# A change to a kernel

A Trainium2 kernel in raw Bass. Each change is traced through the code before it is run; then its result is given, and at the end why.

## The inputs

From the reference program:

~~~python
kernel_name = 'mk_macaron_d1_jaxref_r8_38d75e'
_drawn_inputs = setup_inputs
def setup_inputs(seed: int=0):
    np.random.seed(seed)
    _w = jnp.asarray
    def _L0_attn_setup():
        import jax, jax.numpy as jnp
        import numpy as np
        D_MODEL = 128
        Q_HEADS = 16
        KV_HEADS = 4
        HEAD_DIM = D_MODEL // Q_HEADS
        KV_DIM = HEAD_DIM * KV_HEADS
        GROUPS = Q_HEADS // KV_HEADS
        LN_EPS = 1e-05
        NEG_INF = -10000000000.0
        key = jax.random.key(seed)
        ks = jax.random.split(key, 6)
        b, n = (2, 256)
        def xavier(k, fan_in, fan_out):
            limit = np.sqrt(6.0 / (fan_in + fan_out)).astype(np.float32)
            return jax.random.uniform(k, (fan_in, fan_out), jnp.float32, -limit, limit)
        return {'x': jax.random.normal(ks[0], (b, n, D_MODEL), jnp.float32), 'Wq': xavier(ks[1], D_MODEL, D_MODEL), 'bq': jnp.zeros((D_MODEL,), jnp.float32), 'Wk': xavier(ks[2], D_MODEL, KV_DIM), 'bk': jnp.zeros((KV_DIM,), jnp.float32), 'Wv': xavier(ks[3], D_MODEL, KV_DIM), 'bv': jnp.zeros((KV_DIM,), jnp.float32), 'ln_g': jnp.ones((D_MODEL,), jnp.float32), 'ln_b': jnp.zeros((D_MODEL,), jnp.float32), 'Wo': xavier(ks[4], D_MODEL, D_MODEL), 'bo': jnp.zeros((D_MODEL,), jnp.float32)}
    _L0_attn_in = _L0_attn_setup()
    def _L0_ffn_setup():
        import jax, jax.numpy as jnp
        import numpy as np
        DIM = 128
        HIDDEN = 384
        SCALE = 1.0 / 127.0
        def _dequant(w_int, dtype):
            return w_int.astype(dtype) * jnp.asarray(SCALE, dtype)
        key = jax.random.key(seed)
        k_x, k_g, k_u, k_d = jax.random.split(key, 4)
        x = jax.random.normal(k_x, (4, 256, DIM), dtype=jnp.float32)
        w_gate = jax.random.randint(k_g, (HIDDEN, DIM), -127, 128, dtype=jnp.int32)
        w_up = jax.random.randint(k_u, (HIDDEN, DIM), -127, 128, dtype=jnp.int32)
        w_down = jax.random.randint(k_d, (DIM, HIDDEN), -127, 128, dtype=jnp.int32)
        return {'x': x, 'w_gate': w_gate, 'w_up': w_up, 'w_down': w_down}
    _L0_ffn_in = _L0_ffn_setup()
    _d = {'L0_attn_x': _L0_attn_in['x'], 'L0_attn_Wq': _L0_attn_in['Wq'], 'L0_attn_bq': _L0_attn_in['bq'], 'L0_attn_Wk': _L0_attn_in['Wk'], 'L0_attn_bk': _L0_attn_in['bk'], 'L0_attn_Wv': _L0_attn_in['Wv'], 'L0_attn_bv': _L0_attn_in['bv'], 'L0_attn_ln_g': _L0_attn_in['ln_g'], 'L0_attn_ln_b': _L0_attn_in['ln_b'], 'L0_attn_Wo': _L0_attn_in['Wo'], 'L0_attn_bo': _L0_attn_in['bo'], 'L0_ffn_w_gate': _L0_ffn_in['w_gate'], 'L0_ffn_w_up': _L0_ffn_in['w_up'], 'L0_ffn_w_down': _L0_ffn_in['w_down']}
    _x0 = _d['L0_attn_x']
    _d['L0_attn_x'] = jax.random.normal(jax.random.fold_in(jax.random.key(seed), 1), (8, 512, 128), dtype=_x0.dtype)
    del _x0
    return _d
def setup_inputs(seed=0):
    import zlib
    import numpy as np
    out = dict(_drawn_inputs(seed))
    spreads = {'L0_attn_bq': (0.0, 0.8),
     'L0_attn_bk': (0.0, 0.8),
     'L0_attn_bv': (0.0, 0.8),
     'L0_attn_ln_g': (1.0, 0.6),
     'L0_attn_ln_b': (0.0, 0.8),
     'L0_attn_bo': (0.0, 0.8)}
    factors = {'L0_attn_Wq': 8.0, 'L0_attn_Wk': 8.0, 'L0_attn_Wv': 8.0, 'L0_attn_Wo': 7.215}
    for name, (base, spread) in spreads.items():
        noise = np.random.default_rng([zlib.crc32(name.encode()), seed]).standard_normal(out[name].shape)
        drawn = base * np.exp(spread * noise) if base else spread * noise
        out[name] = jnp.asarray(drawn.astype(out[name].dtype))
    for name, factor in factors.items():
        out[name] = (out[name] * factor).astype(out[name].dtype)
    return out
~~~

## The kernel

This version passes the check below. Parts that the changes do not touch are left out, as marked.

~~~python
from contextlib import ExitStack
import numpy as np
import concourse.bass as bass
from concourse import mybir
F32 = mybir.dt.float32
F16 = mybir.dt.float16
BF16 = mybir.dt.bfloat16
I32 = mybir.dt.int32
ALU = mybir.AluOpType
ACT = mybir.ActivationFunctionType
AX = mybir.AxisListType
P = 128
ENTRIES, TOKENS, D = 8, 512, 128
TILES = TOKENS // P
G, H, HD = 4, 4, 8
KB = 32
BLOCKS = TOKENS // KB
CHUNKS = 3
HIDDEN = CHUNKS * P
EPS = 1e-5
WSCALE = 2.0 ** -7
QSCALE = float(HD) ** -0.5
TANH_SCALE = 0.5 * 128.0 / 127.0
FFN_SCALE = 0.25 * (128.0 / 127.0) ** 3
MASKED = -1e30
PROBS_RING = 8
ADDED = 9
PACK = {}
_at = 0
for _name, _n in (("wqkv", G * P + 2 * P), ("wo", D), ("ln_b", P), ("bo", D),
                  ("bq", G), ("bk", 1), ("bv", 1), ("ln_g", 1), ("ident", P), ("mask_s", P), ("mask_t", P),
                  ("eye", KB), ("block", H * HD), ("low_q", 1), ("low_k", 1), ("neg_half", TILES), ("eps", TILES), ("zero", 1)):
# ... lines 33 to 90 stand in the diff
        return self.before[stage] * per + k
# ... lines 92 to 102 stand in the diff
def macaron(nc, x, packed, wgu, wd, out):
    x_v = x.rearrange("e (i p) d -> e p i d", p=P)
    out_v = out.rearrange("e (i p) d -> e p i d", p=P)
    with ExitStack() as ctx:
        def sb(name, shape, dt=F32):
            return ctx.enter_context(nc.sbuf_tensor(name, [P] + shape, dt))
        def sem(name):
            return ctx.enter_context(nc.semaphore(name))
        params = sb("params", [PACKED])
        def par(name):
            a, z = PACK[name]
            return params[:, a:z]
        wgu_i = sb("wgu_i", [2 * HIDDEN], I32)
        wd_i = sb("wd_i", [HIDDEN], I32)
        wgu_s = sb("wgu_s", [2 * HIDDEN], F16)
        wd_s = sb("wd_s", [HIDDEN], F16)
        NQKV = G * P + 2 * P
        w_hi = sb("w_hi", [NQKV], F16)
        w_lo = sb("w_lo", [NQKV], F16)
        wo_g = sb("wo_g", [D])
        wo_hi = sb("wo_hi", [D], F16)
        wo_lo = sb("wo_lo", [D], F16)
        bo_all = sb("bo_all", [D])
        bq_s = sb("bq_s", [G])
        mask_s = sb("mask_s_b", [P], BF16)
        mask_t = sb("mask_t_b", [P], BF16)
        eye = sb("eye_b", [KB], BF16)
        ident = par("ident")
# ... lines 131 to 137 stand in the diff
        for name in ("ln1", "ln2", "inner", "ln3"):
            ln[name] = dict(
                bn=sb(f"{name}_bn", [TILES, 6]), mv=sb(f"{name}_mv", [TILES, 2]), rstd=sb(f"{name}_rstd", [TILES]),
                var=sb(f"{name}_var", [TILES]), s_var=sem(f"{name}_var_eps"),
                xn=sb(f"{name}_xn", [TILES, D]), hi=sb(f"{name}_hi", [TOKENS], F16), lo=sb(f"{name}_lo", [TOKENS], F16),
                s_bn=sem(f"{name}_tile_stats"), s_mv=sem(f"{name}_moments"), s_rstd=sem(f"{name}_rstd_ready"),
                s_xn=sem(f"{name}_normalised"), s_hi=sem(f"{name}_high_part"))
        gate = sb("gate", [1])
        attended = sb("attended", [TILES, D])
        ln["ln1"]["src"], ln["ln2"]["src"], ln["inner"]["src"], ln["ln3"]["src"] = x_in, x_front, attended, x_att
        ffn = {}
        for st in "FB":
            ffn[st] = dict(
                th=sb(f"{st}_th", [CHUNKS, TOKENS]), a=sb(f"{st}_a", [CHUNKS, TOKENS]), h=sb(f"{st}_h", [CHUNKS, TOKENS]),
                hi=sb(f"{st}_hhi", [CHUNKS, TOKENS], F16), lo=sb(f"{st}_hlo", [CHUNKS, TOKENS], F16),
# ... lines 153 to 163 stand in the diff
        probs = sb("probs", [PROBS_RING, G, TOKENS])
        prob_sum = sb("prob_sum", [G, TOKENS])
        num_t = sb("num_t", [TOKENS])
        den_t = sb("den_t", [TOKENS])
# ... lines 168 to 174 stand in the diff
        weights_ready, wo_scaled, w_high, bias_product = sem("weights_ready"), sem("wo_scaled"), sem("w_high"), sem("bias_product")
        k_cleared = sem("k_diag_cleared")
        filled = [sem(f"work{s}_filled") for s in range(WORK)]
        drained = [sem(f"work{s}_drained") for s in range(WORK)]
        q_high, q_done, k_done, k_placed = sem("q_high"), sem("q_rows_ready"), sem("k_rows_ready"), sem("k_diag_ready")
        v_done = sem("v_diag_ready")
        m_high, m_split, m_turn, m_in_rows = sem("m_high"), sem("m_split"), sem("m_turned_ready"), sem("m_in_q_rows")
        st_filled, exp_done, mix_done, sum_done = sem("st_filled"), sem("exp_done"), sem("mix_done"), sem("prob_sum_done")
        num_out = sem("num_out")
        x_mid_done = sem("x_mid_done")
# ... lines 185 to 196 stand in the diff
        def wait_drained(eng, st, use):
            eng.wait_ge(drained[SLOT[use]], st.work(use))
        def wait_filled(eng, st, use):
            eng.wait_ge(filled[SLOT[use]], st.work(use))
        @block.sync
        def _(sp):
            sp.dma_start(x_in[:, :, :], x_v[0]).then_inc(x_loaded, 16)
            sp.dma_start(params[:, :], packed).then_inc(params_loaded, 16)
# ... lines 205 to 221 stand in the diff
                    sp.dma_start(out_v[bass.ds(st.b - 1, 1)].rearrange("a p i d -> p (a i) d"), y[:, :, :]
                                 ).then_inc(y_free, 16)
            run(sp, piece)
            sp.wait_ge(y_free, 16 + 16 * ENTRIES)
        @block.tensor
        def _(pe):
            mm = nc.tensor.matmul
            pe.wait_ge(params_loaded, 16)
            mm(mix[:, 0:D], par("ln_b"), par("wo"), start=True, stop=True).then_inc(bias_product, 1)
            pe.wait_ge(weights_ready, SETUP)
            pe.wait_ge(k_cleared, 1)
            def begin(st, use):
                wait_for(pe, drained[SLOT[use]], st.work(use) - 1)
                return bank(use)
            def turn_tiles(st, use, src):
                ps = begin(st, use)
                for i in range(TILES):
                    last = nc.tensor.transpose(ps[:, P * i:P * i + P], src[:, P * i:P * i + P], ident)
                last.then_inc(filled[SLOT[use]], 1)
            def three_passes(ps, w_a, w_b, x_a, x_b, start):
                mm(ps, w_a, x_a, start=start, stop=False, skip_group_check=True)
                mm(ps, w_a, x_b, start=False, stop=False, skip_group_check=True)
                return mm(ps, w_b, x_a, start=False, stop=True, skip_group_check=True)
            def piece(st, stage, what, k):
                uses = work_uses((stage, what, k))
                if what in ("keys", "queries", "values"):
                    x2 = ln["ln2"]
                    a = {"keys": WK, "queries": P * k, "values": WV}[what]
                    if what == "keys":
                        s = SLOT[("F", "turn", "ln2", 0)]
                        pe.wait_ge(drained[s], st.work_before(s))
                    ps = begin(st, uses[0])
                    three_passes(ps, w_hi[:, a:a + P], w_lo[:, a:a + P], x2["hi"][:, :], x2["lo"][:, :], True
                                 ).then_inc(filled[SLOT[uses[0]]], 1)
                elif what == "scores":
# ... lines 257 to 296 stand in the diff
                    pe.wait_ge(sum_done, st.upto("B", ADDED, ADDED))
                    ps = begin(st, uses[0])
                    for g in range(G):
                        mm(ps[KB * g:KB * g + KB, :], par("block"), prob_sum[:, g, :], start=True, stop=False,
                           skip_group_check=True)
                    for u in range(ADDED, BLOCKS):
                        for g in range(G):
                            last = mm(ps[KB * g:KB * g + KB, KB * u:TOKENS], par("block"),
                                      probs[:, u % PROBS_RING, g, 0:TOKENS - KB * u], start=False, stop=(u == BLOCKS - 1),
                                      skip_group_check=True)
                    last.then_inc(filled[SLOT[uses[0]]], 1)
                elif what == "turn_out":
                    pe.wait_ge(num_out, st.upto("B", 1, 1))
                    turn_tiles(st, uses[0], num_t)
                    wait_drained(pe, st, ("B", "sums", 0, 0))
                    turn_tiles(st, uses[1], den_t)
                elif what == "turn":
                    L = ln[k]
                    pe.wait_ge(L["s_xn"], st.upto(stage, 1, 1))
                    turn_tiles(st, uses[0], L["xn"][:, :, :].rearrange("p i d -> p (i d)"))
                elif what == "hidden":
                    L, F = ln["ln1" if stage == "F" else "ln3"], ffn[stage]
                    if k == 0:
                        wait_low(st, "ln1" if stage == "F" else "ln3")
                    for j in range(2):
                        ps = begin(st, uses[j])
                        w = wgu_s[:, HIDDEN * j + P * k:HIDDEN * j + P * k + P]
                        mm(ps, w, L["hi"][:, :], start=True, stop=False)
                        mm(ps, w, L["lo"][:, :], start=False, stop=True).then_inc(filled[SLOT[uses[j]]], 1)
                elif what == "down":
                    F = ffn[stage]
                    pe.wait_ge(F["s_lo"], st.upto(stage, CHUNKS, CHUNKS))
                    ps = begin(st, uses[0])
                    for i in range(TILES):
                        for c in range(CHUNKS):
                            for part in ("hi", "lo"):
                                first, stop = (i == 0 and c == 0 and part == "hi"), (c == CHUNKS - 1 and part == "lo")
                                last = mm(ps[:, P * i:P * i + P], F[part][:, c, P * i:P * i + P], wd_s[:, P * c:P * c + P],
                                          start=first, stop=stop, skip_group_check=True)
                    last.then_inc(filled[SLOT[uses[0]]], 1)
                elif what == "out_proj":
                    L = ln["inner"]
                    wait_low(st, "inner")
                    ps = begin(st, uses[0])
                    for i in range(TILES):
                        o, t = ps[:, P * i:P * i + P], slice(P * i, P * i + P)
                        mm(o, L["hi"][:, t], wo_hi[:, :], start=(i == 0), stop=False, skip_group_check=True)
                        mm(o, L["hi"][:, t], wo_lo[:, :], start=False, stop=False, skip_group_check=True)
                        last = mm(o, L["lo"][:, t], wo_hi[:, :], start=False, stop=True, skip_group_check=True)
                    last.then_inc(filled[SLOT[uses[0]]], 1)
            def wait_low(st, name):
                wait_drained(pe, st, ("F" if name == "ln1" else "B", "turn", name, 0))
            run(pe, piece)
        @block.scalar
        def _(act):
            activate = nc.scalar.activation
            act.wait_ge(weights_ready, SETUP)
            def piece(st, stage, what, k):
                uses = work_uses((stage, what, k))
# ... lines 356 to 368 stand in the diff
                             ).then_inc(drained[SLOT[uses[0]]], 1)
                elif what == "values":
                    wait_filled(act, st, uses[0])
# ... lines 372 to 386 stand in the diff
                    nc.scalar.copy(num_t[:, :], mix[:, :]).then_inc(num_out, 1)
                    wait_filled(act, st, uses[0])
                    nc.scalar.copy(den_t[:, :], bank(uses[0])).then_inc(drained[SLOT[uses[0]]], 1)
                elif what == "turn":
                    wait_filled(act, st, uses[0])
                    nc.scalar.copy(ln[k]["hi"][:, :], bank(uses[0])).then_inc(ln[k]["s_hi"], 1)
                elif what == "hidden":
# ... lines 394 to 400 stand in the diff
        def _(dve):
            v = nc.vector
            dve.wait_ge(params_loaded, 16)
            v.tensor_copy(w_hi[:, :], par("wqkv")).then_inc(w_high, 1)
            v.tensor_scalar(wo_g[:, :], par("wo"), par("ln_g"), None, ALU.mult).then_inc(wo_scaled, 1)
            v.tensor_copy(mask_s[:, :], par("mask_s")).then_inc(weights_ready, 1)
            v.tensor_copy(mask_t[:, :], par("mask_t")).then_inc(weights_ready, 1)
            v.tensor_copy(eye[:, :], par("eye")).then_inc(weights_ready, 1)
            v.tensor_scalar(bq_s[:, :], par("bq"), QSCALE, None, ALU.mult).then_inc(weights_ready, 1)
            dve.wait_ge(w_high, 1)
            v.tensor_tensor(w_lo[:, :], par("wqkv"), w_hi[:, :], ALU.subtract).then_inc(weights_ready, 1)
            dve.wait_ge(wo_scaled, 1)
            v.tensor_copy(wo_hi[:, :], wo_g[:, :]).then_inc(w_high, 1)
            dve.wait_ge(w_high, 2)
            v.tensor_tensor(wo_lo[:, :], wo_g[:, :], wo_hi[:, :], ALU.subtract).then_inc(weights_ready, 1)
            dve.wait_ge(bias_product, 1)
            v.tensor_tensor(bo_all[:, :], mix[:, 0:D], par("bo"), ALU.add).then_inc(weights_ready, 1)
            dve.wait_ge(ints_loaded, 32)
            v.tensor_scalar(wgu_s[:, :], wgu_i[:, :], WSCALE, None, ALU.mult).then_inc(weights_ready, 1)
            v.tensor_scalar(wd_s[:, :], wd_i[:, :], WSCALE, None, ALU.mult).then_inc(weights_ready, 1)
            dve.wait_ge(weights_ready, SETUP)
            dve.wait_ge(k_cleared, 1)
            def piece(st, stage, what, k):
                uses = work_uses((stage, what, k))
                if what in ("keys", "queries"):
# ... lines 426 to 444 stand in the diff
                    wait_filled(dve, st, uses[0])
                    v.tensor_reduce(m_all[:, t // 8, heads[0]:heads[0] + nh, t % 8],
                                    bank(uses[0])[:, 0:n * nh].rearrange("p (j n) -> p j n", n=n), AX.X, ALU.max
# ... lines 448 to 465 stand in the diff
                                 ).then_inc(drained[SLOT[uses[1]]], 1)
                    wait_drained(dve, st, uses[1])
                    v.tensor_tensor(attended[:, :, :].rearrange("p i (c d) -> p (i c) d", d=HD),
                                    bank(uses[0]).rearrange("p (c d) -> p c d", d=HD),
                                    rden[:, :].unsqueeze(2).to_broadcast([P, TILES * G * H, HD]), ALU.mult
                                    ).then_inc(drained[SLOT[uses[0]]], 1)
                elif what == "stats":
                    L = ln[k]
                    if k == "ln1":
                        dve.wait_ge(x_loaded, st.upto("F", 16, 16))
                    else:
                        wait_drained(dve, st, {"ln2": ("F", "down", 0, 0), "inner": ("B", "turn_out", 0, 0),
                                               "ln3": ("B", "out_proj", 0, 0)}[k])
                    for i in range(TILES):
                        v.bn_stats(L["bn"][:, i, :], L["src"][:, i, :]).then_inc(L["s_bn"], 1)
                    dve.wait_ge(L["s_bn"], st.upto(stage, TILES, TILES))
                    v.memset(gate[:, :], 0.0)
                    for i in range(TILES):
                        v.bn_aggr(L["mv"][:, i, :], L["bn"][:, i, :]).then_inc(L["s_mv"], 1)
                elif what == "norm":
                    L = ln[k]
                    dve.wait_ge(L["s_rstd"], st.upto(stage, 1, 1))
                    for i in range(TILES):
                        last = v.tensor_scalar(L["xn"][:, i, :], L["src"][:, i, :], L["mv"][:, i, 0:1], L["rstd"][:, i:i + 1],
                                               ALU.subtract, ALU.mult)
                    last.then_inc(L["s_xn"], 1)
                elif what == "turn":
                    L = ln[k]
# ... lines 494 to 500 stand in the diff
                                           op0=ALU.add, op1=ALU.mult).then_inc(drained[SLOT[uses[0]]], 1)
                    wait_filled(dve, st, uses[1])
                    wait_drained(dve, st, uses[0])
                    v.tensor_tensor(F["h"][:, k, :], F["a"][:, k, :], bank(uses[1]), ALU.mult
                                    ).then_inc(drained[SLOT[uses[1]]], 1)
                elif what == "down":
# ... lines 507 to 535 stand in the diff
                            wait_filled(pool, st, ("B", "sums", 0, 0))
                        g_.tensor_tensor(prob_sum[:, :, 0:KB], e[:, :, 0:KB],
                                         par("zero").unsqueeze(2).to_broadcast([P, G, KB]), ALU.add).then_inc(sum_done, 1)
# ... lines 539 to 545 stand in the diff
                    L = ln[k]
                    pool.wait_ge(L["s_mv"], st.upto(stage, TILES, TILES))
# ... lines 548 to 554 stand in the diff
            run(pool, piece)
    return nc
def layout(inputs):
    f = {n[len("L0_attn_"):]: np.asarray(a) for n, a in inputs.items() if n.startswith("L0_attn_")}
    one = np.float32
    def rows(w, keep):
        o = np.zeros(w.shape[:-2] + (H, 4, HD), one)
        for slot in range(3):
            o[..., slot, :] = w
        return o.reshape(keep + (-1,))
    wq, wk = rows(f["Wq"].reshape(D, G, H, HD), (D,)), rows(f["Wk"].reshape(D, H, HD), (D,))
    bq = rows(f["bq"].reshape(G, H, HD), (G,)).T
    wv, bv = np.zeros((D, H, H, HD), one), np.zeros((H, H, HD), one)
    for h in range(H):
        wv[:, h, h], bv[h, h] = f["Wv"][:, HD * h:HD * h + HD], f["bv"][HD * h:HD * h + HD]
    bk = rows(f["bk"].reshape(H, HD), ())
    bk = bk.reshape(H, 4, HD)
    bk[:, 3, 0:2] = -1.0
    row = np.arange(P)
    slot = (row // HD) % 4
    a, k = np.arange(P)[:, None], np.arange(P)[None, :] % KB
    cols = {
        "wqkv": np.concatenate([wq, wk, wv.reshape(D, P)], 1), "wo": f["Wo"], "ln_b": np.repeat(f["ln_b"][:, None], P, 1),
# ... lines 578 to 593 left out
def kernel(**inputs):
# ... lines 595 to 598 left out
    for name, a in zip(("x", "packed", "wgu", "wd"), layout(inputs)):
        arrays[name] = a
        args.append(nc.dram_tensor(name, a.shape, mybir.dt.from_np(a.dtype), kind="ExternalInput").ap())
# ... lines 602 to 605 left out
~~~

## The check

Each version is built for the chip and then run in the instruction-level simulator with its race detector on. The run must end, and the outputs must be finite and agree with the reference within bounds. A version can fail by a data race, a semaphore race, a deadlock, NaN or inf, wrong values, a read of memory that it has not written, or a refusal by the build. The simulator fills memory that was never written with NaN and refuses most reads of bytes that still belong to an earlier tile.

## Change 1, to the kernel above

~~~diff
--- before.py
+++ after.py
@@ -33,58 +33,70 @@
     PACK[_name] = (_at, _at + _n)
     _at += _n
 PACKED = _at
-def timeline():
-    items = [("A", "keys", 0)] + [("A", "queries", g) for g in range(G)]
-    items += [("B", "sums", 0), ("A", "values", 0)]
-    back = [("turn_out", 0), ("stats", "inner"), ("norm", "inner"), ("turn", "inner"), ("out_proj", 0),
-            ("stats", "ln3"), ("norm", "ln3"), ("turn", "ln3"),
-            ("hidden", 0), ("hidden", 1), ("hidden", 2), ("down", 0)]
-    at = dict(zip((3, 5, 7, 9, 12, 14, 17, 19, 22, 25, 28, 32), back))
-    for s, (t, heads) in enumerate(SCORE_TILES):
-        items.append(("A", "scores", s))
-        if s in at:
-            items.append(("B",) + at[s])
-        if s == 20:
-            items.append(("A", "carry", 0))
-        if s + 1 == FIRST_HALF:
-            items.append(("A", "maxima", 0))
-    items.append(("A", "maxima", 1))
-    front = [("stats", "ln1"), ("norm", "ln1"), ("turn", "ln1"), ("hidden", 0), ("hidden", 1),
-             ("hidden", 2), ("down", 0), ("stats", "ln2"), ("norm", "ln2"), ("turn", "ln2")]
-    at = dict(zip((-1, 0, 1, 2, 3, 4, 6, 8, 9, 11), front))
-    items.append(("F",) + at[-1])
-    for u in range(BLOCKS):
-        items.append(("A", "probs", u))
-        if u:
-            items.append(("A", "mix", u - 1))
-        if u in at:
-            items.append(("F",) + at[u])
-    items.append(("A", "mix", BLOCKS - 1))
-    return items
 SCORE_TILES = [(t, tuple(range(h, h + n))) for t in range(BLOCKS)
                for n in ((4 if t < 4 else 2 if t < 8 else 1),) for h in range(0, H, n)]
 FIRST_HALF = sum(t < BLOCKS // 2 for t, _ in SCORE_TILES)
+def spread(stage, pieces, start, end, cost=None):
+    cost = cost or [1] * len(pieces)
+    total, at, placed = sum(cost), 0, []
+    for piece, c in zip(pieces, cost):
+        placed.append((start + (end - start) * at / total, (stage,) + piece))
+        at += c
+    return placed
+def timeline():
+    placed = spread("S", [("keys", 0)] + [("queries", g) for g in range(G)] + [("values", 0)], *AT_PROJECTIONS)
+    scores = spread("S", [("scores", s) for s in range(len(SCORE_TILES))], *AT_SCORES,
+                    [KB * (t + 1) * len(heads) + 130 for t, heads in SCORE_TILES])
+    placed += scores
+    placed += [(scores[FIRST_HALF][0] - 1e-6, ("S", "maxima", 0)), (AT_SCORES[1], ("S", "maxima", 1))]
+    probs = spread("P", [("probs", u) for u in range(BLOCKS)], *AT_PROBS,
+                   [TOKENS - KB * u + 60 for u in range(BLOCKS)])
+    placed += probs
+    places = [at for at, _ in probs] + [AT_PROBS[1]] * 2
+    placed += [(places[u + 1] + 1e-6, ("P", "mix", u)) for u in range(BLOCKS)]
+    placed += [(at, ("B",) + piece) for at, piece in AT_BACK]
+    placed += [(at, ("F",) + piece) for at, piece in AT_FRONT]
+    return [item for _, item in sorted(placed, key=lambda x: x[0])]
+AT_PROJECTIONS = (0.0, 0.07)
+AT_SCORES = (0.11, 0.97)
+AT_PROBS = (0.03, 0.95)
+AT_BACK = [(0.04, ("sums", 0)), (0.10, ("turn_out", 0)), (0.14, ("stats", "inner")), (0.21, ("norm", "inner")),
+           (0.24, ("turn", "inner")), (0.30, ("out_proj", 0)), (0.34, ("stats", "ln3")), (0.41, ("norm", "ln3")),
+           (0.45, ("turn", "ln3")), (0.52, ("hidden", 0)), (0.55, ("gated", 0)), (0.59, ("parts", 0)),
+           (0.60, ("hidden", 1)), (0.63, ("gated", 1)), (0.67, ("parts", 1)),
+           (0.68, ("hidden", 2)), (0.71, ("gated", 2)), (0.75, ("parts", 2)), (0.85, ("down", 0))]
+AT_FRONT = [(0.01, ("stats", "ln1")), (0.08, ("norm", "ln1")), (0.12, ("turn", "ln1")),
+            (0.17, ("hidden", 0)), (0.20, ("gated", 0)), (0.25, ("parts", 0)),
+            (0.26, ("hidden", 1)), (0.29, ("gated", 1)), (0.35, ("parts", 1)),
+            (0.36, ("hidden", 2)), (0.39, ("gated", 2)), (0.44, ("parts", 2)), (0.55, ("down", 0)), (0.60, ("carry", 0)),
+            (0.61, ("stats", "ln2")), (0.70, ("norm", "ln2")), (0.80, ("turn", "ln2"))]
 def work_uses(item):
     stage, what, k = item
     n = {"keys": 1, "queries": 1, "values": 1, "scores": 1, "sums": 1, "turn_out": 2, "turn": 1,
          "hidden": 2, "down": 1, "out_proj": 1}.get(what, 0)
     return [(stage, what, k, j) for j in range(n)]
-WORK = 3
+SCORE_BANKS, OTHER_BANKS = 2, 2
+WORK = SCORE_BANKS + OTHER_BANKS
+ST_BANKS = 3
+STAGES = "FSPB"
 TIMELINE = timeline()
 USES = [u for item in TIMELINE for u in work_uses(item)]
-SLOT = {u: i % WORK for i, u in enumerate(USES)}
-PER = {s: {stage: sum(1 for u in USES if SLOT[u] == s and u[0] == stage) for stage in "FAB"}
+SLOT = {u: i % SCORE_BANKS for i, u in enumerate(u for u in USES if u[1] == "scores")}
+SLOT.update({u: SCORE_BANKS + i % OTHER_BANKS for i, u in enumerate(u for u in USES if u[1] != "scores")})
+PER = {s: {stage: sum(1 for u in USES if SLOT[u] == s and u[0] == stage) for stage in STAGES}
        for s in range(WORK)}
-UNITS = [(u, gs, n) for u in range(BLOCKS)
-         for gs, n in ([((0, 1), 1), ((2, 3), 1)] if TOKENS - KB * u > 256 else [((0, 1, 2, 3), 2)])]
+UNITS = [(u, g, n) for u in range(BLOCKS) for n in (max(k for k in (1, 2, 4) if k == 1 or k * (TOKENS - KB * u) <= 512),)
+         for g in range(0, G, n)]
 UNITS_UPTO = [sum(1 for v, _, _ in UNITS if v <= u) for u in range(BLOCKS)]
 class Step:
-    def __init__(self, b, stages):
-        self.b, self.stages = b, stages
+    LEAD = {"F": 2, "S": 1, "P": 0, "B": -1}
+    def __init__(self, b, parity):
+        self.b, self.parity = b, parity
+        self.before = {stage: b + lead for stage, lead in self.LEAD.items()}
+        self.stages = STAGES
         if isinstance(b, int):
-            self.before = {"F": min(b + 1, ENTRIES), "A": max(b, 0), "B": max(b - 1, 0)}
-        else:
-            self.before = {"F": b + 1, "A": b, "B": b - 1}
+            self.stages = [stage for stage in STAGES if 0 <= self.before[stage] < ENTRIES]
+            self.before = {stage: min(max(n, 0), ENTRIES) for stage, n in self.before.items()}
     def items(self):
         return [i for i in TIMELINE if i[0] in self.stages]
     def upto(self, stage, per, k):
@@ -92,11 +104,11 @@
     def work(self, use):
         s = SLOT[use]
         rank = sum(1 for u in USES[:USES.index(use) + 1] if SLOT[u] == s and u[0] in self.stages)
-        n = self.before
-        return n["F"] * PER[s]["F"] + n["A"] * PER[s]["A"] + (n["B"] * PER[s]["B"] + rank)
+        return self.work_before(s) + rank
     def work_before(self, slot):
-        n = self.before
-        return n["F"] * PER[slot]["F"] + n["A"] * PER[slot]["A"] + n["B"] * PER[slot]["B"]
+        if isinstance(self.b, int):
+            return sum(n * PER[slot][stage] for stage, n in self.before.items())
+        return self.b * sum(PER[slot].values()) + sum(PER[slot][stage] * lead for stage, lead in self.LEAD.items())
 def wait_for(eng, sem, value):
     if not isinstance(value, int) or value > 0:
         eng.wait_ge(sem, value)
@@ -131,7 +143,7 @@
         WK, WV = G * P, G * P + P
         x_in = sb("x_in", [TILES, D])
         x_front = sb("x_front", [TILES, D])
-        x_mid = sb("x_mid", [TILES, D])
+        x_mid = sb("x_mid", [ENTRIES, TILES, D])
         x_att = sb("x_att", [TILES, D])
         y = sb("y", [TILES, D])
         ln = {}
@@ -153,11 +165,11 @@
                 s_th=sem(f"{st}_tanh_ready"), s_hi=sem(f"{st}_hidden_high"), s_lo=sem(f"{st}_hidden_low"))
         q_hi = sb("q_hi", [2, TOKENS], F16)
         q_f = sb("q_f", [2, TOKENS])
-        q_rows = sb("q_rows", [BLOCKS, G, KB], F16)
+        q_rows = sb("q_rows", [2, BLOCKS, G, KB], F16)
         k_rows = sb("k_rows", [TOKENS], F16)
-        k_diag = sb("k_diag", [BLOCKS, H, KB], F16)
+        k_diag = sb("k_diag", [2, BLOCKS, H, KB], F16)
         v_turned = sb("v_turned", [TOKENS])
-        v_diag = sb("v_diag", [BLOCKS, H * HD])
+        v_diag = sb("v_diag", [2, BLOCKS, H * HD])
         m_all = sb("m_all", [2, H, 8])
         m_parts = sb("m_parts", [2, 2, KB], F16)
         m_turned = sb("m_turned", [2, 2, KB], F16)
@@ -168,7 +180,7 @@
         rden = sb("rden", [TILES * G * H])
         work = ctx.enter_context(nc.psum_tensor("work", [P, WORK, 512], F32))
         mix = ctx.enter_context(nc.psum_tensor("mix", [P, 512], F32))
-        st_ps = ctx.enter_context(nc.psum_tensor("st_ps", [P, 2, 2, 512], F32))
+        st_ps = ctx.enter_context(nc.psum_tensor("st_ps", [P, ST_BANKS, 512], F32))
         def bank(use):
             return work[:, SLOT[use], :]
         params_loaded, ints_loaded, x_loaded, y_free = sem("params_loaded"), sem("ints_loaded"), sem("x_loaded"), sem("y_free")
@@ -185,12 +197,15 @@
         SETUP = 9
         block = ctx.enter_context(nc.Block())
         def run(eng, piece):
-            for b, stages in ((-1, "F"), (0, "FA")):
-                step(eng, piece, Step(b, stages))
-            with eng.Fori(1, ENTRIES - 1) as b:
-                step(eng, piece, Step(b, "FAB"))
-            for b, stages in ((ENTRIES - 1, "AB"), (ENTRIES, "B")):
-                step(eng, piece, Step(b, stages))
+            for b in range(-2, 1):
+                step(eng, piece, Step(b, b % 2))
+            with eng.Fori(1, 5, 2) as b:
+                step(eng, piece, Step(b, 1))
+                step(eng, piece, Step(b + 1, 0))
+            for b in range(5, ENTRIES + 1):
+                step(eng, piece, Step(b, b % 2))
+        def st_tile(st, e, n, w):
+            return st_ps[:, e % ST_BANKS, 0:n * w].rearrange("p (j w) -> p j w", w=w)
         def step(eng, piece, st):
             for item in st.items():
                 piece(st, *item)
@@ -205,17 +220,17 @@
             sp.dma_start(wgu_i[:, :], wgu).then_inc(ints_loaded, 16)
             sp.dma_start(wd_i[:, :], wd).then_inc(ints_loaded, 16)
             def piece(st, stage, what, k):
-                if what == "carry" and "F" in st.stages:
-                    sp.wait_ge(x_mid_done, st.upto("A", 1, 1))
-                    sp.dma_start(x_in[:, :, :], x_v[bass.ds(st.b + 1, 1)].rearrange("a p i d -> p (a i) d")
+                if (stage, what) == ("F", "down") and (not isinstance(st.b, int) or st.b + 3 < ENTRIES):
+                    wait_drained(sp, st, (stage, what, k, 0))
+                    sp.dma_start(x_in[:, :, :], x_v[bass.ds(st.b + 3, 1)].rearrange("a p i d -> p (a i) d")
                                  ).then_inc(x_loaded, 16)
                 if what == "maxima":
-                    sp.wait_ge(m_turn, st.upto("A", 2, k + 1))
+                    sp.wait_ge(m_turn, st.upto("S", 2, k + 1))
                     for g in range(G):
                         for part in range(2):
                             row = 3 * HD + part
                             sp.dma_start(
-                                q_rows[row:row + 3 * KB + 1:KB, 8 * k:8 * k + 8, g, :],
+                                q_rows[row:row + 3 * KB + 1:KB, 1 - st.parity, 8 * k:8 * k + 8, g, :],
                                 m_turned[KB * g:KB * g + KB, k, part, :]).then_inc(m_in_rows, 16)
                 if (stage, what) == ("B", "down"):
                     wait_drained(sp, st, (stage, what, k, 0))
@@ -257,40 +272,37 @@
                     t, heads = SCORE_TILES[k]
                     n = KB * (t + 1)
                     if k == 0:
-                        pe.wait_ge(q_done, st.upto("A", G, G))
-                        pe.wait_ge(k_placed, st.upto("A", 1, 1))
+                        pe.wait_ge(q_done, st.upto("S", G, G))
+                        pe.wait_ge(k_placed, st.upto("S", 1, 1))
                     ps = begin(st, uses[0])
                     for j, h in enumerate(heads):
-                        mm(ps[:, n * j:n * j + n], q_rows[:, t, :, :], k_diag[:, 0:t + 1, h, :],
+                        mm(ps[:, n * j:n * j + n], q_rows[:, 1 - st.parity, t, :, :], k_diag[:, 1 - st.parity, 0:t + 1, h, :],
                            start=(j == 0), stop=False, skip_group_check=True)
                     diag = ps[:, 0:n * len(heads)].rearrange("p (j n) -> p j n", n=n)[:, :, n - KB:n]
                     mm(diag, mask_s[:, :], eye[:, :].unsqueeze(1).to_broadcast([P, len(heads), KB]),
                        start=False, stop=True, skip_group_check=True).then_inc(filled[SLOT[uses[0]]], 1)
                 elif what == "probs":
                     if k == 0:
-                        pe.wait_ge(m_in_rows, st.upto("A", 2 * 2 * G * 16, 2 * 2 * G * 16))
+                        pe.wait_ge(m_in_rows, st.upto("P", 2 * 2 * G * 16, 2 * 2 * G * 16))
                     w = TOKENS - KB * k
-                    for e, (u, gs, per) in enumerate(UNITS):
+                    for e, (u, g, n) in enumerate(UNITS):
                         if u != k:
                             continue
-                        wait_for(pe, exp_done, st.upto("A", len(UNITS), e - 1))
-                        for j in range(2):
-                            o = st_ps[:, e % 2, j, 0:per * w]
-                            for i in range(per):
-                                mm(o[:, w * i:w * i + w], k_diag[:, u, :, :], q_rows[:, u:BLOCKS, gs[j * per + i], :],
-                                   start=(i == 0), stop=False, skip_group_check=True)
-                            o = o.rearrange("p (i w) -> p i w", w=w)[:, :, 0:KB]
-                            last = mm(o, mask_t[:, :], eye[:, :].unsqueeze(1).to_broadcast([P, per, KB]),
-                                      start=False, stop=True, skip_group_check=True)
-                        last.then_inc(st_filled, 1)
+                        wait_for(pe, exp_done, st.upto("P", len(UNITS), e + 1 - ST_BANKS))
+                        o = st_tile(st, e, n, w)
+                        for j in range(n):
+                            mm(o[:, j, :], k_diag[:, st.parity, u, :, :], q_rows[:, st.parity, u:BLOCKS, g + j, :],
+                               start=(j == 0), stop=False, skip_group_check=True)
+                        mm(o[:, :, 0:KB], mask_t[:, :], eye[:, :].unsqueeze(1).to_broadcast([P, n, KB]),
+                           start=False, stop=True, skip_group_check=True).then_inc(st_filled, 1)
                 elif what == "mix":
                     w = TOKENS - KB * k
-                    pe.wait_ge(exp_done, st.upto("A", len(UNITS), UNITS_UPTO[k]))
+                    pe.wait_ge(exp_done, st.upto("P", len(UNITS), UNITS_UPTO[k]))
                     if k == 0:
-                        pe.wait_ge(v_done, st.upto("A", 1, 1))
-                        wait_for(pe, num_out, st.upto("A", 1, 0))
+                        pe.wait_ge(v_done, st.upto("P", 1, 1))
+                        wait_for(pe, num_out, st.upto("P", 1, 0))
                     for g in range(G):
-                        last = mm(mix[KB * g:KB * g + KB, KB * k:TOKENS], v_diag[:, k, :], probs[:, k % PROBS_RING, g, 0:w],
+                        last = mm(mix[KB * g:KB * g + KB, KB * k:TOKENS], v_diag[:, st.parity, k, :], probs[:, k % PROBS_RING, g, 0:w],
                                   start=(k == 0), stop=(k == BLOCKS - 1), skip_group_check=True)
                     last.then_inc(mix_done, 1)
                 elif what == "sums":
@@ -356,13 +368,13 @@
                 if what in ("keys", "queries"):
                     if what == "keys":
                         i, scale, bias = 0, 1.0, par("bk")
-                        wait_for(act, q_done, st.upto("A", G, 0))
+                        wait_for(act, q_done, st.upto("S", G, 0))
                     else:
                         i, scale, bias = (k + 1) % 2, QSCALE, bq_s[:, k:k + 1]
                         if k == 1:
-                            act.wait_ge(k_done, st.upto("A", 1, 1))
+                            act.wait_ge(k_done, st.upto("S", 1, 1))
                         elif k > 1:
-                            act.wait_ge(q_done, st.upto("A", G, k - 1))
+                            act.wait_ge(q_done, st.upto("S", G, k - 1))
                     wait_filled(act, st, uses[0])
                     activate(q_hi[:, i, :], bank(uses[0]), ACT.Identity, bias=bias, scale=scale).then_inc(q_high, 1)
                     activate(q_f[:, i, :], bank(uses[0]), ACT.Identity, bias=bias, scale=scale
@@ -372,15 +384,16 @@
                     activate(v_turned[:, :], bank(uses[0]), ACT.Identity, bias=par("bv")).then_inc(drained[SLOT[uses[0]]], 1)
                 elif what == "probs":
                     w = TOKENS - KB * k
-                    wait_for(act, mix_done, st.upto("A", BLOCKS, k + 1 - PROBS_RING))
-                    if k + 1 - PROBS_RING > 0:
-                        act.wait_ge(sum_done, st.upto("A", ADDED, min(max(k + 1 - PROBS_RING, 2), ADDED)))
-                    for e, (u, gs, per) in enumerate(UNITS):
+                    wait_for(act, mix_done, st.upto("P", BLOCKS, k + 1 - PROBS_RING))
+                    if k >= PROBS_RING:
+                        act.wait_ge(sum_done, st.upto("P", ADDED, min(max(k + 1 - PROBS_RING, 2), ADDED)))
+                    elif k == 0:
+                        wait_for(act, sum_done, st.upto("P", ADDED, 0))
+                    for e, (u, g, n) in enumerate(UNITS):
                         if u != k:
                             continue
-                        act.wait_ge(st_filled, st.upto("A", len(UNITS), e + 1))
-                        o = probs[:, k % PROBS_RING, gs[0]:gs[-1] + 1, 0:w].rearrange("p (j i) w -> p j i w", i=per)
-                        activate(o, st_ps[:, e % 2, :, 0:per * w].rearrange("p j (i w) -> p j i w", i=per), ACT.Exp
+                        act.wait_ge(st_filled, st.upto("P", len(UNITS), e + 1))
+                        activate(probs[:, k % PROBS_RING, g:g + n, 0:w], st_tile(st, e, n, w), ACT.Exp
                                  ).then_inc(exp_done, 1)
                 elif what == "sums":
                     act.wait_ge(mix_done, st.upto("B", BLOCKS, BLOCKS))
@@ -394,7 +407,9 @@
                     F = ffn[stage]
                     wait_filled(act, st, uses[0])
                     activate(F["th"][:, k, :], bank(uses[0]), ACT.Tanh, scale=TANH_SCALE).then_inc(F["s_th"], 1)
-                    wait_drained(act, st, uses[1])
+                elif what == "parts":
+                    F = ffn[stage]
+                    wait_drained(act, st, (stage, "hidden", k, 1))
                     nc.scalar.copy(F["hi"][:, k, :], F["h"][:, k, :]).then_inc(F["s_hi"], 1)
             run(act, piece)
         @block.vector
@@ -426,19 +441,19 @@
                     wait_drained(dve, st, uses[0])
                     i = 0 if what == "keys" else (k + 1) % 2
                     o, low, s = ((k_rows[:, :].rearrange("p (u c) -> p u c", c=KB), par("low_k"), k_done)
-                                 if what == "keys" else (q_rows[:, :, k, :], par("low_q"), q_done))
+                                 if what == "keys" else (q_rows[:, 1 - st.parity, :, k, :], par("low_q"), q_done))
                     v.scalar_tensor_tensor(out=o, in0=q_hi[:, i, :].rearrange("p (u c) -> p u c", c=KB), scalar=low,
                                            in1=q_f[:, i, :].rearrange("p (u c) -> p u c", c=KB),
                                            op0=ALU.mult, op1=ALU.add).then_inc(s, 1)
                 if what == "keys":
-                    dve.wait_ge(k_done, st.upto("A", 1, 1))
+                    dve.wait_ge(k_done, st.upto("S", 1, 1))
                     for h in range(H):
                         r = slice(KB * h, KB * h + KB)
-                        last = v.tensor_copy(k_diag[r, :, h, :], k_rows[r, :].rearrange("p (u c) -> p u c", c=KB))
+                        last = v.tensor_copy(k_diag[r, 1 - st.parity, :, h, :], k_rows[r, :].rearrange("p (u c) -> p u c", c=KB))
                     last.then_inc(k_placed, 1)
                 elif what == "values":
                     wait_drained(dve, st, uses[0])
-                    v.transpose(v_diag[:, :, :].rearrange("p u c -> p (u c)"), v_turned[:, :]).then_inc(v_done, 1)
+                    v.transpose(v_diag[:, 1 - st.parity, :, :].rearrange("p u c -> p (u c)"), v_turned[:, :]).then_inc(v_done, 1)
                 elif what == "scores":
                     t, heads = SCORE_TILES[k]
                     n, nh = KB * (t + 1), len(heads)
@@ -448,18 +463,19 @@
                                     ).then_inc(drained[SLOT[uses[0]]], 1)
                 elif what == "maxima":
                     last_tile = (FIRST_HALF if k == 0 else len(SCORE_TILES)) - 1
-                    wait_drained(dve, st, ("A", "scores", last_tile, 0))
+                    wait_drained(dve, st, ("S", "scores", last_tile, 0))
                     m = m_all[:, k, :, :].rearrange("p h t -> p (h t)")
                     v.tensor_copy(m_parts[:, k, 0, :], m).then_inc(m_high, 1)
-                    dve.wait_ge(m_high, st.upto("A", 2, k + 1))
+                    dve.wait_ge(m_high, st.upto("S", 2, k + 1))
                     v.tensor_tensor(m_parts[:, k, 1, :], m, m_parts[:, k, 0, :], ALU.subtract).then_inc(m_split, 1)
-                    dve.wait_ge(m_split, st.upto("A", 2, k + 1))
-                    wait_for(dve, m_in_rows, st.upto("A", 4 * G * 16, 0))
+                    dve.wait_ge(m_split, st.upto("S", 2, k + 1))
+                    wait_for(dve, m_in_rows, st.upto("S", 4 * G * 16, 0))
                     v.transpose(m_turned[:, k, :, :].rearrange("p a c -> p (a c)"),
                                 m_parts[:, k, :, :].rearrange("p a c -> p (a c)")).then_inc(m_turn, 1)
                 elif what == "carry":
-                    v.tensor_tensor(x_mid[:, :, :], x_front[:, :, :], bo_all[:, :].unsqueeze(1).to_broadcast([P, TILES, D]),
-                                    ALU.add).then_inc(x_mid_done, 1)
+                    dve.wait_ge(drained[SLOT[("F", "down", 0, 0)]], st.work(("F", "down", 0, 0)))
+                    v.tensor_tensor(entry(x_mid, st.b + 2), x_front[:, :, :],
+                                    bo_all[:, :].unsqueeze(1).to_broadcast([P, TILES, D]), ALU.add).then_inc(x_mid_done, 1)
                 elif what == "turn_out":
                     wait_filled(dve, st, uses[1])
                     v.reciprocal(rden[:, :], bank(uses[1]).rearrange("p (c d) -> p c d", d=HD)[:, :, 0]
@@ -494,7 +510,8 @@
                     dve.wait_ge(L["s_hi"], st.upto(stage, 1, 1))
                     v.tensor_tensor(L["lo"][:, :], bank(uses[0]), L["hi"][:, :], ALU.subtract
                                     ).then_inc(drained[SLOT[uses[0]]], 1)
-                elif what == "hidden":
+                elif what == "gated":
+                    uses = work_uses((stage, "hidden", k))
                     F = ffn[stage]
                     dve.wait_ge(F["s_th"], st.upto(stage, CHUNKS, k + 1))
                     v.scalar_tensor_tensor(out=F["a"][:, k, :], in0=F["th"][:, k, :], scalar=1.0, in1=bank(uses[0]),
@@ -507,29 +524,32 @@
                     wait_filled(dve, st, uses[0])
                     if stage == "B":
                         dve.wait_ge(y_free, 16 + st.upto("B", 16, 0))
-                    elif "A" in st.stages:
-                        dve.wait_ge(x_mid_done, st.upto("A", 1, 1))
+                    else:
+                        wait_for(dve, x_mid_done, st.upto("F", 1, 0))
                     o, res = (x_front, x_in) if stage == "F" else (y, x_att)
                     v.scalar_tensor_tensor(out=flat(o), in0=bank(uses[0]), scalar=FFN_SCALE, in1=flat(res),
                                            op0=ALU.mult, op1=ALU.add).then_inc(drained[SLOT[uses[0]]], 1)
                 elif what == "out_proj":
                     wait_filled(dve, st, uses[0])
                     dve.wait_ge(x_mid_done, st.upto("B", 1, 1))
-                    v.tensor_tensor(flat(x_att), bank(uses[0]), flat(x_mid), ALU.add).then_inc(drained[SLOT[uses[0]]], 1)
+                    v.tensor_tensor(x_att[:, :, :], bank(uses[0]).rearrange("p (i d) -> p i d", d=D), entry(x_mid, st.b - 1),
+                                    ALU.add).then_inc(drained[SLOT[uses[0]]], 1)
+            def entry(t, e):
+                return t[:, e] if isinstance(e, int) else t[:, bass.ds(e, 1)].rearrange("p e i d -> p (e i) d")
             def flat(t):
                 return t[:, :, :].rearrange("p i d -> p (i d)")
             run(dve, piece)
         @block.gpsimd
         def _(pool):
             g_ = nc.gpsimd
-            g_.memset(k_diag[:, :, :, :], 0.0).then_inc(k_cleared, 1)
+            g_.memset(k_diag[:, :, :, :, :], 0.0).then_inc(k_cleared, 1)
             g_.memset(y[:, 0, 0:1], 0.0).then_inc(y_free, 16)
             pool.wait_ge(weights_ready, SETUP)
             def piece(st, stage, what, k):
                 uses = work_uses((stage, what, k))
                 if what == "mix" and k < ADDED:
                     w = TOKENS - KB * k
-                    pool.wait_ge(exp_done, st.upto("A", len(UNITS), UNITS_UPTO[k]))
+                    pool.wait_ge(exp_done, st.upto("P", len(UNITS), UNITS_UPTO[k]))
                     e = probs[:, k % PROBS_RING, :, 0:w]
                     if k == 0:
                         if "B" in st.stages:
@@ -539,7 +559,7 @@
                     elif k == 1:
                         g_.tensor_tensor(prob_sum[:, :, KB:TOKENS], probs[:, 0, :, KB:TOKENS], e, ALU.add).then_inc(sum_done, 1)
                     else:
-                        pool.wait_ge(sum_done, st.upto("A", ADDED, k))
+                        pool.wait_ge(sum_done, st.upto("P", ADDED, k))
                         o = prob_sum[:, :, KB * k:TOKENS]
                         g_.tensor_tensor(o, o, e, ALU.add).then_inc(sum_done, 1)
                 elif what == "stats":
@@ -548,7 +568,7 @@
                     g_.tensor_tensor(L["var"][:, :], L["mv"][:, :, 1], par("eps"), ALU.add).then_inc(L["s_var"], 1)
                     pool.wait_ge(L["s_var"], st.upto(stage, 1, 1))
                     g_.tensor_tensor(L["rstd"][:, :], L["var"][:, :], par("neg_half"), ALU.pow).then_inc(L["s_rstd"], 1)
-                elif what == "hidden":
+                elif what == "parts":
                     F = ffn[stage]
                     pool.wait_ge(F["s_hi"], st.upto(stage, CHUNKS, k + 1))
                     g_.tensor_tensor(F["lo"][:, k, :], F["h"][:, k, :], F["hi"][:, k, :], ALU.subtract).then_inc(F["s_lo"], 1)
~~~

### Trace

**Step 1. The diff in order.**
- Timeline: stages become F, S, P, B; pieces are sorted by place; `gated` and `parts` split from `hidden`.
- Banks: `work` 3→4 (scores 0–1, others 2–3), `st_ps` 4→3 banks, `UNITS` regrouped.
- `Step`: leads 2, 1, 0, −1, with parity.
- Buffers: `x_mid` gains ENTRIES; `q_rows`, `k_diag`, `v_diag` gain a factor of 2.
- `run`: steps −2..0, a loop over 1 and 3 with two steps each, then 5..8.
- sp: `x_in` reload moves to F `down`; maxima DMAs pick a parity.
- pe/act/dve/pool: counts renamed, parity added, a `sum_done` wait at k = 0, `entry()` for `x_mid`, a wider memset.

**Step 2. Step coverage.** `Fori(1, 5, 2)` gives b = 1, 3, so steps 1–4. F handles entries 0..7 at b = −2..5, S at −1..6, P at 0..7, B at 1..8. Parities are b mod 2. S writes `1 - st.parity` for entry b+1, and P reads `st.parity` for entry b: the same slot one step later. The last loop reload is `x_v[4 + 3]`; step 5 fails `st.b + 3 < ENTRIES`.

**Step 3. PSUM.** `work` 4 + `mix` 1 + `st_ps` 3 = 8 banks of 2 KiB, which is the whole of PSUM.

**Step 4. Is the three-bank ring safe between entries?** w > 256 for u = 0..7 gives 32 units, u = 8..11 gives 8, u = 12..15 gives 4: 44 in all. Within an entry, unit e waits `e + 1 - ST_BANKS` = e−2, so unit e−3 has been read. At the next entry, unit 0 uses bank 0, last used by unit 42, yet its wait, 44b−2, covers only unit 41. However, mix 15 earlier on the tensor queue waits `UNITS_UPTO[k]` = 44 of the previous entry. That wait closes the gap.

**Step 5. Can two-bank sharing deadlock?** `hidden` takes both other banks until `gated`. Any other-bank piece between them at which DVE waits would have PE wait for a drain queued behind DVE's own wait. F pairs lie at .17/.20, .26/.29, .36/.39; between them stands no other bank use. B pairs are .52/.55, .60/.63, .68/.71. F `down` is also at 0.55, but `placed += ... AT_BACK` precedes `AT_FRONT` and the sort is stable, so B `gated` 0 comes first. At .60, `carry` uses no bank; at .70, `norm` uses none. No cycle here.

**Step 6. Does probs 0 (.03) overwrite probabilities before B `sums` (.04)?** `sums` reads u = 9..15, ring slots 1..7. Slot 0 held u = 8, read by mix 8 and the pool add. ACT waits `mix_done` 16b−7, which is mix 8, and `sum_done` 9b, which covers all adds. Slot 1 is written by probs 1 at .129, after ACT `sums` waits for the filled bank. For k = 8 the count min(max(1,2),9) = 2 covers both pool readers of slot 0.

**Step 7. `prob_sum` and `mix`.** Pool k = 0 waits for B `sums` filled. PE mix 0 waits `num_out` ≥ b, which includes the B copy of this step at .04. At b = 0 no B exists, and `wait_for` skips zero.

**Step 8. Double buffers.** S in step b overwrites the slot of entry b−1. Its PE readers (probs 15, mix 15) are queued before keys of step b, and the DVE writes follow `filled` through ACT. The maxima DMAs add 16 × 16 = 256 per entry; P waits 256b+256, the full count, which matches the Trainium skill's DMA rule that only the full increment means landed. The second-half scores read tiles 8..15 while the first DMAs write 0..7.

**Step 9. `x_mid`.** `carry` waits for F `down` drained and writes entry b+2. `out_proj` reads b−1 after `x_mid_done` ≥ b. With one slot per entry nothing is overwritten. sp reloads `x_in` only after F `down` drained, its last reader.

**Step 10. `hidden` split.** ACT `parts` waits for `(stage, "hidden", k, 1)` drained, which DVE raises with `h`. Pool then waits `s_hi`, PE `down` waits `s_lo`. No wait was lost.

**Step 11. SBUF space, bytes per partition.** Growth is large: `x_mid` +14336, `q_rows` +4096, `k_diag` +4096, `v_diag` +2048, so +24576.
- `params`: 1618 × 4 = 6472. Integer weights 3072 + 1536, `wgu_s`/`wd_s` 1536 + 768, `w_hi`/`w_lo` 3072, `wo_*` 1024, `bo_all` 512, `bq_s` 16, masks and eye 576. Subtotal 18584.
- `x_in`, `x_front`, `x_att`, `y` 8192, `x_mid` 16384: 43160.
- Four `ln` sets of 96+32+16+16+2048+1024+1024 = 4256: 60184. `gate`, `attended` 2052: 62236.
- Two `ffn` sets of 3×6144 + 2×3072 = 24576: 111388.
- `q_hi` 2048, `q_f` 4096, `q_rows` 8192, `k_rows` 1024, `k_diag` 8192, `v_turned` 2048, `v_diag` 4096: 141084. Maxima buffers 768: 141852.
- `probs` 65536, `prob_sum` 8192, `num_t`, `den_t` 4096, `rden` 256: 219932.

That is 214.8 KiB. The Trainium skill's SBUF page gives 224 KiB active, less 16 KiB of DMA-descriptor scratch, about 208 KiB = 212992 bytes usable. The total exceeds it by 6940 bytes. Before the change it was 195356, which fits. All these tensors are entered in one `ExitStack`, so none is released early.

**Step 12. Can the excess be excused?** The total lies below the bare 229376 bytes, so only a kernel built without the scratch would fit. The lines that construct `nc` are left out and no printed line gives the scratch back.

**Step 13. Other operands.** The pool memset covers [P, 2, 16, 4, 32], contiguous. `entry` with a loop value rearranges to [P, 4, 128], matching the other operands.

**Step 14. Weighing.** Ordering, parity, ring and bank counts all close; the riskiest ordering, unit 0 against unit 42's bank, is closed by the wait of mix 15. What remains is the allocation, met before anything runs: 219932 bytes against 212992. The forecast is a refusal for space, with doubt because the unseen construction of `nc` could change the reserve.

Verdict before the run: the build refuses it (chance of passing: 40 in 100).

### Result

The version was refused by the build.

~~~text
AssertionError: ran out of SBUF while allocating tensor prob_sum (dt.float32[128, 4, 512]); need 8192B, have 5248B (base=224096, top=229344)
  line 623, in kernel: macaron(nc, *args, out)
  line 177, in macaron: prob_sum = sb("prob_sum", [G, TOKENS])
  line 120, in sb: return ctx.enter_context(nc.sbuf_tensor(name, [P] + shape, dt))
~~~

## Trying a fix

Step 11 found this: `prob_sum` needs 8192 B against 5248 B left; with `num_t`, `den_t` and `rden` behind it, the shortfall is 7296 B, within the growth of `x_mid` and the doubled buffers. Reusing `th` for `a` saves 12288 B and keeps the new buffering.

~~~diff
--- before.py
+++ after.py
@@ -161,5 +161,5 @@
         for st in "FB":
             ffn[st] = dict(
-                th=sb(f"{st}_th", [CHUNKS, TOKENS]), a=sb(f"{st}_a", [CHUNKS, TOKENS]), h=sb(f"{st}_h", [CHUNKS, TOKENS]),
+                th=sb(f"{st}_th", [CHUNKS, TOKENS]), h=sb(f"{st}_h", [CHUNKS, TOKENS]),
                 hi=sb(f"{st}_hhi", [CHUNKS, TOKENS], F16), lo=sb(f"{st}_hlo", [CHUNKS, TOKENS], F16),
                 s_th=sem(f"{st}_tanh_ready"), s_hi=sem(f"{st}_hidden_high"), s_lo=sem(f"{st}_hidden_low"))
@@ -515,9 +515,9 @@
                     F = ffn[stage]
                     dve.wait_ge(F["s_th"], st.upto(stage, CHUNKS, k + 1))
-                    v.scalar_tensor_tensor(out=F["a"][:, k, :], in0=F["th"][:, k, :], scalar=1.0, in1=bank(uses[0]),
+                    v.scalar_tensor_tensor(out=F["th"][:, k, :], in0=F["th"][:, k, :], scalar=1.0, in1=bank(uses[0]),
                                            op0=ALU.add, op1=ALU.mult).then_inc(drained[SLOT[uses[0]]], 1)
                     wait_filled(dve, st, uses[1])
                     wait_drained(dve, st, uses[0])
-                    v.tensor_tensor(F["h"][:, k, :], F["a"][:, k, :], bank(uses[1]), ALU.mult
+                    v.tensor_tensor(F["h"][:, k, :], F["th"][:, k, :], bank(uses[1]), ALU.mult
                                     ).then_inc(drained[SLOT[uses[1]]], 1)
                 elif what == "down":
~~~

The remaining allocations fit with about 4992 B spare. The new risk is the longer life of `th`: the product into `h` now reads it. ACT waits in `parts` for that product's drain before it reaches the next entry's Tanh, so no overwrite can race. The in-place operation covers identical elements. What remains is a fault in the reordered pipeline that the refusal hid; the traced waits make a pass likely. Chance of passing: 83 in 100.

The patched version was refused by the build.

~~~text
IndexError: For AP AP { tensor: Py(0x7f8ce35493a0), offset: Int(0), ap: BoxedI64Pairs([[65536, 8], [128, 128], [16384, 4], [1, 128]]), const_val: None, runtime_checks: RuntimeChecks(None), dep_tracking_offset: None }, index DynSlice(start=RuntimeValue(val=BinaryOp(left=RuntimeValue(val=RegisterHandles(handles=(RegisterHandle(name="SP_SP_run_fori_98_i_snap_101", engine=SP),)), min_val=1, max_val=4, guaranteed_mod_val=0, out_of_modulus=1), right=RuntimeValue(val=4, min_val=4, max_val=4, guaranteed_mod_val=0, out_of_modulus=4), op=add), min_val=5, max_val=8, guaranteed_mod_val=0, out_of_modulus=1), size=1, step=1), with start_max=8, for dimension 0 is out of range [0, 8). This range may be overly conservative - you can refine it with nc.s_assert_within/ge/le()
  line 239, in _: run(sp, piece)
  line 204, in run: step(eng, piece, Step(b + 1, 0))
  line 211, in step: piece(st, *item)
[cut]
~~~

### A second try, on top of the first

The run shows the SBUF refusal gone; a fault it hid now stops the build. The message, cut after its third frame, concerns the `x_v` reload in `Step(b + 1, 0)`. `Fori(1, 5, 2)` takes values 1 and 3, yet the register's recorded maximum is 4, the stop less one. The reload adds 1 for the second step and 3 for the entry, so the derived maximum is 8, outside [0, 8); the largest real index is 7. Step 2 counted values, not this bound. The change set it off by pairing steps in a stride-two loop. A repair must supply an exact bound: two trips counted by `i`, with `b = i * 2 + 1`, bound `b` by 3. The check stays, as do both trips and parities.

~~~diff
--- before.py
+++ after.py
@@ -200,5 +200,6 @@
             for b in range(-2, 1):
                 step(eng, piece, Step(b, b % 2))
-            with eng.Fori(1, 5, 2) as b:
+            with eng.Fori(0, 2) as i:
+                b = i * 2 + 1
                 step(eng, piece, Step(b, 1))
                 step(eng, piece, Step(b + 1, 0))
~~~

The derived maximum of the reload index becomes 3 + 1 + 3 = 7, inside `x_v`; `x_mid` reaches 6 at most. Waits already multiply loop expressions by integers, so `i * 2 + 1` should lower, though its use inside a slice index is new. The same steps 1 to 4 run with the same counts. Remaining risks are that expression's lowering and an ordering fault not yet reached by a run; a pass is likelier than not. Chance of passing: 77 in 100.

The patched version passed the check.

The pass confirms that the tensors fit and that the build accepts `i * 2 + 1` inside the slice index; the patched version was not run on a chip. It meets both refusals: the product kept in `a` now takes the bytes of `th`, and the recorded maximum of `b` is 3. The second try changes no step that runs, since `b` still takes 1 and 3; it gives the build's range check an exact bound, and no access outside `x_v` was there to remove. It gives up only the separate `a`, and adds no wait. Every buffer that the change enlarged stays so. The first try by itself only got the build past the allocation; the pass is that of both tries together.

## Why change 1 failed

Two rules decide the case. All SBUF tensors enter one `ExitStack`, so they add up, and the Trainium skill's SBUF page subtracts the DMA-descriptor scratch from the 224 KiB. Before the change the smaller buffers kept the sum inside the limit.

The second rule is the build's own: a slice is judged by the recorded range of its index, and a stride-two loop records the stop less one, not the last value taken. Before the change the reload index was `st.b + 1`, under `Fori(1, ENTRIES - 1)`, so its derived maximum was 7, inside `x_v`. In the changed loop the recorded maximum is 4, and the lead of 3 and the 1 of the paired step bring it to 8, although the values really taken reach only 7 and never left the tensor.

On a chip. The build refuses this version, so no program exists and nothing reaches a chip.

The trace in hindsight. Step 11 decided the first refusal. Its sums hold when recounted, 195356 before the change included.

No step decides the second: step 2 rightly gives `x_v[4 + 3]` as the last reload of the loop, but the build judges the range it derives.

Step 12 rested on left-out lines, the construction of `nc`. The first message shows a base 16708 bytes above the 207388 bytes of the tensors through `probs`: likely the 16384-byte scratch and 324 bytes more, padding among them.

The refusals gave no evidence on the ordering findings of steps 4 to 10; the patched version ran under the race detector and bears them out.

To carry over. When a change adds or enlarges SBUF buffers, add up the bytes per partition of all tensors that are allocated together and compare with 224 KiB less the 16 KiB descriptor scratch, leaving some hundred bytes for padding. When a change gives a loop a stride or a slice index a larger offset, check the index also with the loop value at the stop less one.
